# A change to a kernel

A Trainium2 kernel in raw Bass. Each change is traced through the code before it is run; then its result is given, and at the end why.

## The inputs

From the reference program:

~~~python
kernel_name = 'mk_flamingo_gated_d1_seqx_r2_81eb84'
~~~

The reference program's inputs, by name, type and shape:

~~~text
x: float32 [8, 512, 512]
ctx_1024: float32 [8, 512, 512]
g_xattn: float32 [1]
g_ffn: float32 [1]
L0_xattn_Wq_c: float32 [512, 512]
L0_xattn_bq_c: float32 [512]
L0_xattn_Wk_s: float32 [512, 512]
L0_xattn_bk_s: float32 [512]
L0_xattn_Wv_s: float32 [512, 512]
L0_xattn_bv_s: float32 [512]
L0_xattn_Wq_s: float32 [512, 512]
L0_xattn_bq_s: float32 [512]
L0_xattn_Wk_c: float32 [512, 512]
L0_xattn_bk_c: float32 [512]
L0_xattn_Wv_c: float32 [512, 512]
L0_xattn_bv_c: float32 [512]
L0_xattn_Wg: float32 [512, 1024]
L0_xattn_bg: float32 [512]
L0_ffn_router_w: float32 [512, 8]
L0_ffn_router_b: float32 [8]
L0_ffn_expert_w: float32 [8, 512, 512]
L0_ffn_expert_b: float32 [8, 512]
~~~

## The kernel

This version passes the check below. Parts that the changes do not touch are left out, as marked.

~~~python
from contextlib import ExitStack
import concourse.bass as bass
from concourse import mybir
from concourse.alu_op_type import AluOpType as ALU
F32 = mybir.dt.float32
F32R = mybir.dt.float32r
BF16 = mybir.dt.bfloat16
I32 = mybir.dt.int32
ACT = mybir.ActivationFunctionType
AX = mybir.AxisListType.X
P = 128
B, L, H, E = 8, 512, 512, 8
C = H // P
T = L // P
N = B * L
SCALE = float(H) ** -0.5
EPS = 1e-5
HI, LO = 0, 1
PASSES = ((HI, HI), (HI, LO), (LO, HI))
TILES = (N + E * (P - 1)) // P
SLOTS = E * N + TILES * P
EARLY = 20
ROWS, NORMED, PAIR, BIAS, BANK, OUT = 6, 3, 3, 7, 4, 4
LOADS = 4
SP_LOADS = 4
FIRST_LATE = 14
FILLS = 5
LINE = 16
ROWX = H + LINE
PARTS = 3
WG_S, A_X, A_C, CT, XT, WV_S, WV_C, WG_C, PAIRS = range(9)
# ... lines 32 to 36 left out
        self.sync, self.scalar, self.vector, self.gpsimd, self.tensor = sync, scalar, vector, gpsimd, tensor
def f32(ap):
# ... lines 39 to 45 stand in the diff
    x1_dram = nc.dram_tensor("x1_rows", (N + 1, ROWX), F32, kind="Internal").ap()
    x1_early = nc.dram_tensor("x1_rows_early", (N - L, ROWX), F32, kind="Internal").ap()
    list_dram = nc.dram_tensor("token_lists", (SLOTS, LINE), I32, kind="Internal").ap()
    with ExitStack() as top:
        def sb(name, shape, dt=F32):
            return top.enter_context(nc.sbuf_tensor(name, shape, dt))
# ... lines 52 to 63 left out
        k.tanh_g = sb("tanh_g", [P, 2])
        k.router_parts = sb("router_parts", [P, C, PARTS, E], BF16)
# ... lines 66 to 73 left out
        k.x1_tile = sb("x1_tile", [P, 2, H])
# ... lines 75 to 77 left out
        with nc.sbuf_tensor("pairs_as_f32", [P, 2, 2 * C * L], F32) as pairs_as_f32:
            k.pairs_as_f32 = pairs_as_f32
        k.mm_bank, k.tr_bank, k.u_bank = (
            [top.enter_context(nc.psum_tensor(f"{name}{i}", [P, 512], F32)) for i in range(n)]
            for name, n in (("mm", 2), ("tr", 2), ("u", C)))
        weights = weights_part(nc, top, k, x1_dram, list_dram,
                               dict(Wq_c=Wq_c, bq_c=bq_c, Wk_s=Wk_s, bk_s=bk_s, bv_s=bv_s, Wq_s=Wq_s,
# ... lines 85 to 91 stand in the diff
        with nc.Block(no_gpsimd_drain=True) as block:
            @block.sync
            def _(sp):
                attention.sync(sp, weights.sync(sp), experts.sync(sp))
# ... lines 96 to 107 left out
def product(pe, bank, lhsT, rhs, start=True, stop=True, before=lambda c: None):
# ... lines 109 to 116 left out
def await_count(engine, carrier, semaphore, count):
    engine.wait_ge(semaphore, count)
    engine.sem_inc(carrier, 1)
# ... lines 120 to 127 left out
    kind = name.rstrip("0123456789")
    digits = [int(x) for x in name[len(kind):]]
    return kind, 0, digits[0] if len(digits) == 2 else 0, digits[-1]
def weights_part(nc, top, k, x1_dram, list_dram, w):
    arena, ident, desk = k.arena, k.ident, k.slot_as_f32[A_C]
    bank, b_bank, row_bank = k.u_bank, k.mm_bank[0], k.tr_bank[0]
    column_bank = (k.mm_bank[0], k.tr_bank[1], k.tr_bank[1])
    def sem(name):
        return top.enter_context(nc.semaphore(name))
    place = [0]
    def on_desk(n, rows=P):
# ... lines 139 to 141 left out
    b_rows, b_cols, ones = on_desk(P, 7 * C), on_desk(4 * C), on_desk(P)
# ... lines 143 to 145 left out
    router_sb, router_rest = in_parts[:, 0], in_parts[:, 1:3]
# ... lines 147 to 153 left out
    b_loaded, small_loaded, filled, drams_filled = sem("b_loaded"), sem("small_loaded"), sem("filled"), sem("drams_filled")
# ... lines 155 to 226 left out
        def then(ins):
            done[0] += 1
            ins.then_inc(pool_chain, 1)
            pool.wait_ge(pool_chain, done[0])
# ... lines 231 to 243 left out
        then(pool.iota(list_i, pattern=[[N, E]], base=0, channel_multiplier=0))
# ... lines 245 to 256 left out
    def vector(dve):
        links = [0]
        def then(ins):
            links[0] += 1
            ins.then_inc(dve_links, 1)
            dve.wait_ge(dve_links, links[0])
        def split_router():
            rest = router_sb
            for part in range(PARTS):
                dve.tensor_copy(k.router_parts[:, :, part], rest).then_inc(router_split, 1)
                dve.wait_ge(router_split, 2 * part + 1)
                if part < PARTS - 1:
                    dve.tensor_tensor(router_rest[:, part], rest, k.router_parts[:, :, part],
                                      ALU.subtract).then_inc(router_split, 1)
                    dve.wait_ge(router_split, 2 * part + 2)
                    rest = router_rest[:, part]
        def run(step):
# ... lines 274 to 280 left out
            elif kind == "SC":
                for n in range(d + 1):
                    if i == 0:
                        ins = dve.tensor_scalar(folded[d][n], raw[d][n][:, i], column(d, n, i), None, ALU.mult)
                    else:
                        dve.wait_ge(folded_up, folded_so_far(d, n, i - 1))
                        ins = dve.scalar_tensor_tensor(folded[d][n], raw[d][n][:, i], column(d, n, i), folded[d][n],
                                                       ALU.mult, ALU.add)
                    ins.then_inc(folded_up, 1)
            elif kind == "W":
                for n in range(2):
# ... lines 292 to 309 stand in the diff
                                  ALU.subtract).then_inc(group_lo, 1)
        return run
    def tensor(pe):
        def first_matrix(i, ms):
            for n, (a, b) in enumerate(((HI, HI), (LO, HI), (HI, LO))):
# ... lines 315 to 323 left out
        def run(step):
# ... lines 325 to 339 left out
            elif kind == "FOLD":
                if i == 0:
                    pe.wait_ge(b_ready, 1)
                    for m in range(C):
                        for c in range(C):
                            last = pe.matmul(column_bank[0][:, m:m + 1], raw[0][1][:, c, m * P:(m + 1) * P],
                                             column(0, 1, c), start=c == 0, stop=c == C - 1)
                else:
                    at = i - 1
                    pe.wait_ge(folded_up, folded_so_far(at, at, C - 1))
                    pe.wait_ge(fold_read, i)
                    if at == 1:
# ... lines 352 to 357 stand in the diff
            elif kind == "WARM":
                pe.wait_ge(consts, 1)
# ... lines 360 to 362 left out
    part = Part(sync, scalar, vector, gpsimd, tensor)
    part.nat_lo, part.folded_up, part.fold_read, part.drams_filled = nat_lo, folded_up, fold_read, drams_filled
    part.group_mm, part.group_lo, part.router_split = group_mm, group_lo, router_split
    part.first_stats = first_stats
    return part
def steps_of_a_batch(first, last):
    def one(kind, rel, d, i):
        return [(kind, rel, d, i)]
    cur = lambda kind, d, i: one(kind, 0, d, i)
    prev = (lambda kind, i: one(kind, -1, 0, i)) if not first else (lambda kind, i: [])
    nxt = (lambda kind, i: one(kind, 1, 0, i)) if not last else (lambda kind, i: [])
    late = (lambda *ns: [("WT", 0, 0, n) for n in ns]) if first else (lambda *ns: [])
    load = (lambda *ks: [("EX", 0, 0, n) for n in ks]) if last else (lambda *ks: [])
    if first:
        names = """Q00 W11 SM0 Q01 W12 Q02 W13 SC00 SC01 Q03 SC02 SC03 A10 SC10 WT0 A11 SC11 SC12 FOLD1 SC13 XD0 CT0 A12
                   CT1 WT1 CT2 A13 CT3 XD1 FOLD2 XD2 XD3 AH10 AH11 AL10 S00
# ... lines 379 to 401 stand in the diff
    s += cur("S", 1, 1) + keep(1) + nxt("XD", 0) + cur("S", 1, 2) + keep(2)
    s += cur("S", 1, 3) + keep(3) + cur("NP", 1, 3) + table(0) + nxt("CD", 2) + cur("V", 1, 0) + late(13, 14)
    s += nxt("XT", 0) + load(8) + cur("PT", 1, 0) + load(9)
    s += cur("V", 1, 1) + load(10) + nxt("CD", 3) + late(15) + cur("PT", 1, 1) + table(1) + load(11, 12) + cur("U", 1, 0)
    s += load(13) + nxt("CT", 0) + nxt("XS", 1)
# ... lines 407 to 417 left out
def steps_of_the_last_gate(cur, load):
# ... lines 419 to 423 left out
    s += cur("GS", 0, 0) + [("TN", 0, 0, 0)] + load(28) + cur("GS", 0, 1) + load(29, 30)
    return s + cur("GS", 0, 2) + load(31) + [("TP", 0, 0, 0)] + cur("GS", 0, 3)
IN_PLACES = {("C", 0): (0, 1), ("C", 2): (0, 2), ("X", 2): (0, 3),
             ("C", 1): (1, 1), ("C", 3): (1, 2), ("X", 3): (1, 3),
             ("X", 0): (2, 1), ("X", 1): (2, 2)}
# ... lines 429 to 442 stand in the diff
    bg_half, tanh_g, router_parts = k.bg_half, k.tanh_g, k.router_parts
    rank_of_e, list_end = k.rank_of_e, k.list_end
    minus_half, token_ids, in_tile = k.minus_half, k.token_ids, k.in_tile
    junk, bn_x, mv_x, x1_tile = k.junk, k.bn_x, k.mv_x, k.x1_tile
    def sb(name, shape, dt=F32):
        return scope.enter_context(nc.sbuf_tensor(name, shape, dt))
    def sem(name):
        return top.enter_context(nc.semaphore(name))
# ... lines 451 to 453 left out
    probs = sb("probs", [P, T, L])
    diff = sb("diff", [P, H])
    normed = sb("normed", [P, H])
    normed_t = sb("normed_t", [P, 2, C, P], BF16)
    row_next = sb("row_next", [P, 2, T])
    bn_1 = sb("bn_1", [P, 6])
    stats_flat = sb("stats", [P, 4 * T + LINE - 4])
    stats = stats_flat[:, 0:4 * T].rearrange("p (t s) -> p t s", s=4)
# ... lines 462 to 466 left out
    logit = sb("logit", [P, T, E])
    l_max = sb("l_max", [P, T])
    l_exp = sb("l_exp", [P, T, E])
    l_pick = sb("l_pick", [P, T, E])
    l_best = sb("l_best", [P, T])
# ... lines 472 to 485 stand in the diff
    wt_loaded, wt_hi, wt_lo = [sem(f"wt_loaded{i}") for i in range(C)], sem("wt_hi"), sem("wt_lo")
    ex_loaded, ex_hi, ex_lo = [sem(f"ex_loaded{i}") for i in range(E + 1)], sem("ex_hi"), sem("ex_lo")
    q_hi, v_hi, u_hi, pt_hi, ct_hi, xt_hi = (sem(n) for n in ("q_hi", "v_hi", "u_hi", "pt_hi", "ct_hi", "xt_hi"))
    q_lo, v_lo, u_lo, pt_lo, ct_lo, xt_lo = (sem(n) for n in ("q_lo", "v_lo", "u_lo", "pt_lo", "ct_lo", "xt_lo"))
    neg_top_ready, exp_done, probs_ready = sem("neg_top_ready"), sem("exp_done"), sem("probs_ready")
# ... lines 491 to 497 stand in the diff
        sem(n) for n in ("shifted", "l_exp_done", "one_hot_ready", "ranks_read", "slots_ready", "gate_ready"))
# ... lines 499 to 501 left out
    res_loaded = [sem("res_loaded0"), sem("res_loaded1")]
    last_res_loaded = [sem(f"last_res_loaded{i}") for i in range(1, T)]
    x1_stored = [sem("x1_stored0"), sem("x1_stored1")]
    stats_stored = sem("stats_stored")
    x1_copied, stats_copied = [sem("x1_copied0"), sem("x1_copied1")], sem("stats_copied")
    dve_chain, pool_chain = sem("dve_chain"), sem("pool_chain")
    waits_passed, waits_passed_dve = sem("waits_passed_by_pool"), sem("waits_passed_by_dve")
    waits_passed_sp = sem("waits_passed_by_sp")
    def per_dir(b, d, i):
        return 8 * b + 4 * d + i + 1
    def per_batch(b, i):
        return 4 * b + i + 1
    def per_slot(b, t):
        return 2 * b + t // 2 + 1
    def tile(i):
        return slice(i * P, (i + 1) * P)
# ... lines 518 to 522 left out
        buf, nth = places[kind, t]
# ... lines 524 to 531 left out
        return in_tile[:, place_of("C", b, t), 0:H]
# ... lines 533 to 546 left out
    def keys_of(d):
        return CT if d == 0 else XT
    def queries_of(d):
        return XT if d == 0 else CT
# ... lines 551 to 560 stand in the diff
            engine.wait_ge(q_mm, per_dir(B - 1, 0 if place == A_X else 1, C - 1))
        elif place in (WV_S, WV_C, XT):
            engine.wait_ge(v_mm, per_dir(B - 1, 0 if place == WV_S else 1, T - 1))
        elif place == PAIRS:
            engine.wait_ge(u_mm, per_dir(B - 1, 1, C - 1))
        else:
            engine.wait_ge(gc_mm, 1)
        rows = expert_w[place - 1].rearrange("(c p) d -> p c d", p=P)
        halves = [slice(0, C)] if n < E - 1 else [slice(0, C // 2), slice(C // 2, C)]
        for half, cs in enumerate(halves):
            engine.dma_start(k.slot_as_f32[place][:, LO, cs], rows[:, cs]).then_inc(ex_loaded[n + half], 16)
    def tr_bank_of(step):
# ... lines 573 to 590 stand in the diff
                return gate_bank[i]
            if kind in IN_TR:
                return tr_bank_of(step)
            if kind not in IN_MM:
                return None
            self.n += 1
            return mm_bank[(self.n - 1) % 2]
    def wait_readers(pe, b, step):
        kind, rel, d, i = step
        if kind == "Q":
            pe.wait_ge(q_lo, per_dir(b + rel, d, i))
        elif kind == "V":
            pe.wait_ge(v_lo, per_dir(b + rel, d, i))
        elif kind == "S":
            pe.wait_ge(exp_done, per_dir(b + rel, d, i))
        elif kind == "PT":
            pe.wait_ge(pt_lo, per_dir(b + rel, d, i))
        elif kind in ("G", "GS"):
            pe.wait_ge(tanh_done, per_batch(b + rel, i))
        elif kind == "XT":
# ... lines 611 to 618 stand in the diff
        def rows(b, t):
            return bass.ds(b * L + t * P, P)
        def after_x(b, t):
            await_count(sp, waits_passed_sp, xt_tr, per_batch(b, t))
            await_count(sp, waits_passed_sp, x_dotted, per_batch(b, t))
        def after_c(b, t):
            await_count(sp, waits_passed_sp, c_dotted, per_batch(b, t))
        def load_x(b, t):
            buf = place_of("X", b, t)
            sp.dma_start(in_tile[:, buf, 0:H], x_rows[rows(b, t), :]).then_inc(in_loaded[buf], 16)
# ... lines 629 to 644 stand in the diff
            if not last:
                sp.dma_start(x1_early[rows(b, t), 0:H], x1_of(b, t)).then_inc(x1_copied[t % 2], 16)
        def store_stats(b, last=False):
# ... lines 648 to 664 stand in the diff
            else:
                await_count(sp, waits_passed_sp, q_mm, per_dir(b - 1, 1, C - 1))
            to = k.slot_as_f32[PAIRS if first else CT][:, LO]
            sp.dma_start(to, ctx_columns[bass.ds(b, 1)].rearrange("o (c p) l -> p (o c) l", p=P)).then_inc(ct_loaded, 16)
        def load_late(n):
            place, w = LATE[n], late_weights[n]
            if place == WG_C:
                sp.wait_ge(weights.nat_lo, 2 * C)
                sp.wait_ge(weights.fold_read, 1)
# ... lines 674 to 676 left out
        def load_next(b, first=False):
# ... lines 678 to 715 left out
        for buf, inc in ((0, 16), (1, 32), (2, 16)):
            sp.sem_inc(in_loaded[buf], inc)
# ... lines 718 to 720 left out
        load_columns_of_c(0, first=True)
# ... lines 722 to 724 left out
        load_late(LATE.index(WG_C))
# ... lines 726 to 763 stand in the diff
                experts_run(kind, i)
            elif kind == "MX":
                store_x1(B - 1, i, last=True)
            elif kind == "RK":
                store_stats(B - 1, last=True)
    def tensor(pe, weights_run, experts_run):
        weights_group_lo, weights_router_split = weights.group_lo, weights.router_split
# ... lines 771 to 777 stand in the diff
                name = f"mm{products[0] % 2}"
                bank = mm_bank[products[0] % 2]
                products[0] += 1
            if held[name]:
                ago, prev = held[name]
                wait_readers(pe, b - (before_loop - ago), prev)
            held[name] = before_loop, step
            return bank
        turn = [0]
        def transposes(bank, block_of):
            for n in range(4):
                last = pe.transpose(bank[:, tile(n)], block_of(n), ident[:])
            return last
        def run(b, steps):
            here = turn[0]
            for step in steps:
# ... lines 794 to 851 left out
                elif kind == "GC":
# ... lines 853 to 858 left out
                    if i == T - 1:
                        last.then_inc(gc_mm, 1)
                elif kind == "GS":
                    product(pe, bank[:], lambda a, c: arena[:, WG_S, a, c, tile(i)],
                            lambda p, c: q_pair[:, p, c], start=False,
                            before=lambda c: pe.wait_ge(u_lo, per_dir(b, 1, c)) if i == 0 else None
                            ).then_inc(g_mm, 1)
                elif kind == "XT":
                    pe.wait_ge(x_normed, per_batch(bb, i))
# ... lines 868 to 889 stand in the diff
                elif kind in EXPERTS_STEPS:
                    experts_run(kind, i)
                elif kind == "RK":
# ... lines 893 to 908 left out
        for step in steps_after():
# ... lines 910 to 913 left out
    def scalar(act, weights_run, experts_run):
        banks = Banks()
        run_weights, fill_lists, lists_filled = weights_run
        def run(b, steps, first=False):
            for kind, rel, d, i in steps:
                bb = b + rel
                bank = banks.take((kind, rel, d, i))
                if kind == "Q":
                    act.wait_ge(q_mm, per_dir(b, d, i))
                    if first and d == 0 and i == 0:
                        act.wait_ge(weights.fold_read, 1)
                    act.activation(q_pair[:, HI, i], bank[:], ACT.Identity,
                                   bias=c_col[:, d, i:i + 1]).then_inc(q_hi, 1)
                elif kind == "V":
                    act.wait_ge(v_mm, per_dir(b, d, i))
# ... lines 929 to 935 stand in the diff
                elif kind == "PT":
                    act.wait_ge(pt_tr, per_dir(b, d, i))
# ... lines 938 to 943 stand in the diff
                                       bias=bv_col[:, d, m:m + 1]).then_inc(u_hi, 1)
                elif kind == "KC":
                    if i == 0:
# ... lines 947 to 950 left out
                        else:
                            act.wait_ge(lg_mm, 4 * b)
# ... lines 953 to 972 left out
                elif kind in ("WT", "WH"):
                    if C <= i < C + FILLS:
                        fill_lists(i - C)
                    if LATE[i // C] == WG_C and i % C == 0:
                        act.wait_ge(weights.folded_up, C)
                    act.wait_ge(wt_loaded[i // C], 16)
                    act.activation(arena[:, LATE[i // C], HI, i % C], late_raw(i), ACT.Copy).then_inc(wt_hi, 1)
                elif kind == "XN" and not (first and rel == 0):
                    act.wait_ge(x_scaled, per_batch(bb, i))
# ... lines 982 to 1001 stand in the diff
                elif kind == "EL":
                    load_expert(act, i)
                elif kind == "EX":
                    e, c = expert_chunk(i)
                    act.wait_ge(ex_loaded[i // C + (1 if i >= E * C - C // 2 else 0)], 16)
                    act.activation(arena[:, e, HI, c], k.slot_as_f32[e][:, LO, c], ACT.Copy).then_inc(ex_hi, 1)
# ... lines 1008 to 1015 left out
        for step in steps_after():
# ... lines 1017 to 1020 left out
    def vector(dve, weights_run, experts_run):
        banks = Banks()
        chain = {"base": 0, "n": 0}
        def then(ins):
            chain["n"] += 1
            ins.then_inc(dve_chain, 1)
            dve.wait_ge(dve_chain, chain["base"] + chain["n"])
# ... lines 1028 to 1035 left out
        def low(to, bank, hi, bias=None):
# ... lines 1037 to 1039 left out
        def run(b, steps, here_first=False):
            for kind, rel, d, i in steps:
# ... lines 1042 to 1114 left out
                elif kind == "XD":
# ... lines 1116 to 1119 left out
                    dve.wait_ge(x_dotted, per_batch(bb, i))
                elif kind == "CD":
                    buf = place_of("C", bb, i)
                    dve.wait_ge(in_loaded[buf], loads_of("C", bb, i))
                    dve.tensor_tensor_reduce(out=junk[:], in0=c_of(bb, i), in1=u_row[:, 1], scale=SCALE,
                                             scalar=u_const[:, 1:2], op0=ALU.mult, op1=ALU.add,
# ... lines 1126 to 1139 stand in the diff
                    if i == 0:
                        dve.wait_ge(stats_stored, 16 * bb + 16)
                        dve.wait_ge(stats_copied, 16 * bb + 16)
                    bn_ready(dve.bn_stats(bn_1[:], x1))
# ... lines 1144 to 1159 stand in the diff
                    dve.wait_ge(ex_hi, i + 1)
                    raw = k.slot_as_f32[e][:, LO, c]
                    dve.tensor_tensor(arena[:, e, LO, c], raw, f32(arena[:, e, HI, c]), ALU.subtract).then_inc(ex_lo, 1)
                elif kind in WEIGHTS_STEPS:
                    weights_run((kind, rel, d, i))
# ... lines 1165 to 1171 stand in the diff
                    dve.tensor_tensor(logit[:], logit[:], l_max[:].unsqueeze(2).to_broadcast([P, T, E]),
                                      ALU.subtract).then_inc(shifted, 1)
                    dve.wait_ge(shifted, bb + 1)
                    then(dve.scalar_tensor_tensor(l_pick[:], logit[:], 0.0,
# ... lines 1176 to 1204 left out
        for step in steps_after():
# ... lines 1206 to 1211 left out
        def then(ins):
            chain["n"] += 1
            ins.then_inc(pool_chain, 1)
            await_count(pool, waits_passed, pool_chain, chain["base"] + chain["n"])
# ... lines 1216 to 1224 left out
        def run(b, steps, after=False):
# ... lines 1226 to 1263 left out
        for step in steps_after():
# ... lines 1265 to 1268 left out
    part = Part(sync, scalar, vector, gpsimd, tensor)
    part.listed, part.ex_lo = listed, ex_lo
# ... lines 1271 to 1283 stand in the diff
    weights = k.arena[:, 1:1 + E]
    def sem(name):
        return top.enter_context(nc.semaphore(name))
# ... lines 1287 to 1298 left out
    sums = in_u(2 * E).rearrange("p (n e) -> p n e", e=E)
# ... lines 1300 to 1304 left out
    normed = [c2s[:, 2 * H:3 * H], c2s[:, 3 * H:4 * H], q[:, 4 * H:5 * H]]
# ... lines 1306 to 1308 left out
    bias = [c2s[:, 7 * H:8 * H], q[:, 7 * H:8 * H], slot[:, 7 * H:8 * H]] + [attention.probs[:, t] for t in range(T)]
# ... lines 1310 to 1316 left out
        sem(n) for n in ("rows_normed", "rows_transposed", "rows_hi", "rows_lo", "expert_mm", "bias_added", "y_ready"))
    chain_s = sem("e_chain")
    def sync(sp):
# ... lines 1320 to 1323 left out
        def load_late_idx(group):
            first = EARLY + LOADS * group
            for n in range(first, min(first + LOADS, TILES)):
                load_idx(n)
        def load_bias(n):
            if n == 0:
                sp.wait_ge(attention.gc_mm, 1)
# ... lines 1331 to 1337 stand in the diff
                sp.wait_ge(e_out, n - BIAS + 1)
            e = sp.value_load(expert_i[0:1, bass.ds(n, 1)], min_val=0, max_val=E - 1)
            sp.dma_start(bias[n % BIAS], expert_b[bass.ds(e, 1), :].rearrange("o d -> (o d)").partition_broadcast(P)
                         ).then_inc(bias_loaded[n % BIAS], 16)
        def run(kind, i):
            if kind == "IX":
                if i == 0:
                    sp.wait_ge(starts_ready, 1)
                    sp.wait_ge(attention.listed, 16 * T * (B - 1))
# ... lines 1347 to 1440 left out
        def then(ins):
            links[0] += 1
            ins.then_inc(chain_s, 1)
            dve.wait_ge(chain_s, links[0])
# ... lines 1445 to 1528 left out
    def tensor(pe):
# ... lines 1530 to 1539 left out
        def run(kind, i):
            if kind == "TP":
                transpose_rows(0)
            elif kind == "T":
# ... lines 1544 to 1552 left out
                if i < BANK:
                    pe.wait_ge(attention.nd_used, 4 * B - BANK + i + 1)
# ... lines 1555 to 1561 left out
_INS = ["x", "ctx_1024", "g_xattn", "g_ffn", "L0_xattn_Wq_c", "L0_xattn_bq_c", "L0_xattn_Wk_s", "L0_xattn_bk_s",
# ... lines 1563 to 1569 stand in the diff
    from concourse import mybir as _mybir
# ... lines 1571 to 1578 left out
        args.append(nc.dram_tensor(name, a.shape, _mybir.dt.from_np(a.dtype), kind="ExternalInput").ap())
# ... lines 1580 to 1583 left out
~~~

## The check

Each version is built for the chip and then run in the instruction-level simulator with its race detector on. The run must end, and the outputs must be finite and agree with the reference within bounds. A version can fail by a data race, a semaphore race, a deadlock, NaN or inf, wrong values, a read of memory that it has not written, or a refusal by the build. The simulator fills memory that was never written with NaN and refuses most reads of bytes that still belong to an earlier tile. The race detector takes semaphore waits and drains, with what follows from them, as order. Queue order serves between TensorE's matmuls and transposes, except in the row-tile case below; on another engine it does not order a compute instruction's write after an earlier compute instruction's read, whatever the distance. It also counts as data races, when nothing orders them, two engines on one PSUM bank and 32-partition quadrant, reads included; two matmuls from different row tiles of one tiling mode into one bank and quadrant; and two Pool instructions in which different Q7 cores both read or both write the same 16 partitions, the cores being counted from each operand's start partition. A wait on an engine's compute instruction covers its earlier compute instructions. Most reads of SBUF or PSUM bytes last written under another tensor's name are refused, padding included.

## Change 1, to the kernel above

~~~diff
--- before.py
+++ after.py
@@ -39,7 +39,7 @@
     return ap.bitcast(F32)
 def gated_attention_and_experts(nc, x, ctx_in, g_xattn, g_ffn, Wq_c, bq_c, Wk_s, bk_s, bv_s,
                                 Wq_s, bq_s, Wk_c, bk_c, bv_c, bg, router_w, router_b,
-                                expert_w, expert_b, ctx_columns, Wv_s_columns, Wv_c_columns, Wg_columns, out):
+                                expert_w, expert_b, x_columns, ctx_columns, Wv_s_columns, Wv_c_columns, Wg_columns, out):
     x_rows = x.rearrange("b l h -> (b l) h")
     c_rows = ctx_in.rearrange("b l h -> (b l) h")
     out_rows = out.rearrange("b l h -> (b l) h")
@@ -85,7 +85,7 @@
                                         bq_s=bq_s, Wk_c=Wk_c, bk_c=bk_c, bv_c=bv_c, bg=bg, g_xattn=g_xattn,
                                         g_ffn=g_ffn, router_w=router_w, router_b=router_b))
         with ExitStack() as scope:
-            attention = attention_part(nc, scope, top, k, x_rows, c_rows, ctx_columns, x1_dram, x1_early, list_dram,
+            attention = attention_part(nc, scope, top, k, x_rows, c_rows, x_columns, ctx_columns, x1_dram, x1_early, list_dram,
                                        expert_w, (Wv_s_columns, Wv_c_columns, Wg_columns[0:H, :],
                                                   Wg_columns[H:2 * H, :]), weights)
         experts = experts_part(nc, top, k, x1_dram, x1_early, list_dram, out_rows, expert_b, attention)
@@ -292,18 +292,20 @@
                     dve.wait_ge(nat_hi, 8 * d + 2 * i + n + 1)
                     dve.tensor_tensor(pair[d][n][:, LO, i], raw[d][n][:, i], f32(pair[d][n][:, HI, i]),
                                       ALU.subtract).then_inc(nat_lo, 1)
-            elif kind == "SM":
-                dve.wait_ge(scalars_ready, 1)
-                split_router()
             elif kind == "FOLD":
                 dve.wait_ge(fold_mm, i + 1)
                 if i != 1:
                     ins = dve.tensor_copy(k.c_col[:, i // 2], column_bank[i][:, 0:C])
+                if i == 1:
+                    sums = column_bank[i][:, 2 * C:2 * C + E].unsqueeze(1).to_broadcast([P, C, E])
+                    then(dve.scalar_tensor_tensor(router_sb, sums, -1.0 / H, router_sb, ALU.mult, ALU.add))
                 if i != 0:
                     dve.tensor_scalar(k.u_const[:, i - 1:i], column_bank[i][:, C:C + 1], SCALE, None, ALU.mult)
                     ins = dve.tensor_copy(k.u_row[:, i - 1], row_bank[:])
                 ins.then_inc(fold_read, 1)
                 dve.wait_ge(fold_read, i + 1)
+                if i == 1:
+                    split_router()
             elif kind in ("AE", "AL"):
                 dve.wait_ge(group_hi, C * d + i + 1)
                 dve.tensor_tensor(arena[:, A_X + d, LO, i], bank[i][:], f32(arena[:, A_X + d, HI, i]),
@@ -352,6 +354,10 @@
                         for m in range(C):
                             pe.matmul(column_bank[i][:, m:m + 1], folded[1][1][:, m * P:(m + 1) * P], ones[:, 0:1],
                                       start=True, stop=True)
+                    if at == 0:
+                        pe.wait_ge(scalars_ready, 1)
+                        for c in range(C):
+                            pe.matmul(column_bank[i][:, 2 * C:2 * C + E], ones, router_sb[:, c], start=c == 0, stop=c == C - 1)
                     pe.matmul(column_bank[i][:, C:C + 1], ones, b_const[:, at:at + 1], start=True, stop=True)
                     last = pe.matmul(row_bank[:], ones, folded[at][0], start=True, stop=True)
                 last.then_inc(fold_mm, 1)
@@ -379,23 +385,23 @@
                    AL11 WH2 S01 WL2 WH3 S02 WL3 S03 NP03"""
         s = [step_of(name) for name in names.split()]
     else:
-        s = cur("Q", 0, 0) + cur("Q", 0, 1) + cur("Q", 0, 2)
-        s += prev("M", 0) + prev("M", 1) + prev("MX", 0) + prev("MX", 1) + prev("BS", 0)
-        s += cur("Q", 0, 3) + prev("BS", 1) + prev("M", 2) + prev("M", 3) + prev("NM", 0) + prev("NM", 1)
+        s = cur("Q", 0, 0) + prev("XR", 0) + prev("XR", 1) + cur("Q", 0, 1) + prev("XR", 2) + prev("XR", 3)
+        s += cur("Q", 0, 2) + prev("M", 0) + prev("M", 1) + prev("MX", 0) + prev("MX", 1) + prev("BS", 0)
+        s += cur("Q", 0, 3) + prev("BS", 1) + prev("M", 2) + prev("M", 3)
         s += cur("S", 0, 0) + cur("S", 0, 1) + prev("MX", 2)
         s += cur("S", 0, 2) + prev("MX", 3) + cur("S", 0, 3) + cur("NP", 0, 3)
     opened = (lambda names: [step_of(name) for name in names.split()]) if first else (lambda names: [])
     s += prev("NT", 0) + prev("BS", 2) + cur("V", 0, 0) + opened("AE12") + cur("PT", 0, 0) + opened("AE13")
-    s += prev("NR", 0) + cur("V", 0, 1) + prev("BS", 3) + opened("CD0")
+    s += prev("NR", 0) + prev("NT", 1) + cur("V", 0, 1) + prev("BS", 3) + opened("CD0")
     s += load(0)
-    s += prev("LG", 0) + late(4) + cur("U", 0, 0) + prev("LR", 0) + prev("NM", 2) + cur("PT", 0, 1) + opened("CD1") + prev("NT", 1)
-    s += prev("NR", 1) + cur("V", 0, 2) + cur("PT", 0, 2) + opened("CD2") + late(5) + load(1) + cur("U", 0, 1) + prev("LG", 1)
-    s += prev("LR", 1) + prev("NM", 3) + late(6) + cur("V", 0, 3) + cur("PT", 0, 3) + opened("CD3") + load(2) + prev("NT", 2)
-    s += cur("U", 0, 2) + prev("NR", 2) + late(7) + cur("U", 0, 3) + late(8) + prev("LG", 2) + prev("LR", 2)
+    s += prev("LG", 0) + late(4) + cur("U", 0, 0) + prev("NR", 1) + cur("PT", 0, 1) + opened("CD1") + prev("NT", 2)
+    s += prev("LG", 1) + cur("V", 0, 2) + prev("NR", 2) + cur("PT", 0, 2) + opened("CD2") + late(5) + load(1)
+    s += cur("U", 0, 1) + prev("NT", 3) + prev("LG", 2) + late(6) + cur("V", 0, 3) + prev("NR", 3) + cur("PT", 0, 3)
+    s += opened("CD3") + load(2) + prev("LG", 3) + cur("U", 0, 2) + prev("LR", 3) + late(7) + cur("U", 0, 3) + late(8)
     table = (lambda i: one("TB", 0, 0, i)) if last else (lambda i: [])
-    s += cur("Q", 1, 0) + prev("NT", 3) + late(9, 10) + prev("NR", 3) + load(3) + nxt("CD", 0)
+    s += cur("Q", 1, 0) + late(9, 10) + load(3) + nxt("CD", 0)
     s += cur("Q", 1, 1) + late(11) + load(4) + nxt("CD", 1) + nxt("XS", 0)
-    s += cur("Q", 1, 2) + prev("LG", 3) + late(12) + prev("LR", 3) + prev("RT", 0) + load(5)
+    s += cur("Q", 1, 2) + late(12) + prev("RT", 0) + load(5)
     s += cur("Q", 1, 3) + load(6, 7)
     keep = lambda *ns: [("KC", 0, 0, n) for n in ns]
     s += nxt("XN", 0) + cur("S", 1, 0) + prev("RK", 0) + keep(0)
@@ -429,14 +435,14 @@
 IN_PLACES_FIRST = {("C", 0): (0, 2), ("C", 3): (0, 3), ("C", 1): (1, 3), ("C", 2): (2, 2)}
 IN_LOADS = (3, 3, 2)
 def steps_after():
-    names = """GA5 T0 M0 M1 MX0 MX1 T1 BS0 M2 M3 T2 NM0 BS1 MX2 T3 NT0 NM1 MX3 BS2 T4 NR0 BS3 T5 LG0 LR0 NT1 NM2 NR1
-               T6 LG1 LR1 NT2 NM3 NR2 T7 LG2 LR2 NT3 NR3 T8 LG3 LR3 RT0 IW0 T9 RK0 T10 TB3 RS1
-               T11 TB4 RS2 T12 TB5 RS3 TB6 LI0"""
-    names = names.split() + [f"T{n}" for n in range(13, TILES)] + ["END0"]
+    names = """GA5 XR0 T0 XR1 XR2 T1 XR3 M0 M1 MX0 MX1 T2 BS0 NT0 M2 M3 MX2 MX3 T3 NR0 BS1 T4 LG0 NT1 NR1 BS2
+               T5 LG1 NT2 NR2 BS3 T6 LG2 NT3 NR3 T7 LG3 LR3 RT0 IW0 T8 RK0 T9 TB3 RS1
+               T10 TB4 RS2 T11 TB5 RS3 TB6 LI0"""
+    names = names.split() + [f"T{n}" for n in range(12, TILES)] + ["END0"]
     return [(name.rstrip("0123456789"), 0, 0, int(name.lstrip("ABCDEFGHIJKLMNOPQRSTUVWXYZ"))) for name in names]
 EXPERTS_STEPS = ("TB", "GA", "IW", "TN", "TP", "T", "LI", "END")
 EXPERT_ORDER = (A_X, WV_S, A_C, CT, XT, WV_C, PAIRS, WG_C)
-def attention_part(nc, scope, top, k, x_rows, c_rows, ctx_columns, x1_dram, x1_early, list_dram, expert_w,
+def attention_part(nc, scope, top, k, x_rows, c_rows, x_columns, ctx_columns, x1_dram, x1_early, list_dram, expert_w,
                    late_weights, weights):
     arena, ident, ones_bf, before_bf = k.arena, k.ident, k.ones_bf, k.before_bf
     u_row, u_const, c_col, bv_col = k.u_row, k.u_const, k.c_col, k.bv_col
@@ -472,14 +478,15 @@
     one_hot = sb("one_hot", [P, T, E], BF16)
     slot_i = sb("slot_i", [P, T], I32)
     kept = (normed[:], diff[:], normed_t[:].rearrange("p n c t -> p (n c t)").bitcast(F32), x1_tile[:, 1])
-    def part_of_rows(i, part):
-        if part < 2:
-            return normed_t[:, part]
-        return (normed, diff)[i % 2][:, 0:H // 2].bitcast(BF16).rearrange("p (c t) -> p c t", c=C)
+    thirds = [h for whole in (normed_t[:].rearrange("p n c t -> p (n c t)"), normed[:].bitcast(BF16), diff[:].bitcast(BF16))
+              for h in (whole[:, 0:L], whole[:, L:2 * L])]
+    def part_of_x1t(b, i, part):
+        buf = 0 if isinstance(b, int) and b == B - 1 else i % 2
+        return thirds[PARTS * buf + part]
     mm_bank, tr_bank, u_bank = k.mm_bank, k.tr_bank, k.u_bank
     gate_bank = mm_bank + tr_bank
     q_mm, v_mm, s_mm, u_mm, g_mm = sem("q_mm"), sem("v_mm"), sem("s_mm"), sem("u_mm"), sem("g_mm")
-    pt_tr, xt_tr, m_tr, nt_tr = sem("pt_tr"), sem("xt_tr"), sem("m_tr"), sem("nt_tr")
+    pt_tr, xt_tr, m_tr = sem("pt_tr"), sem("xt_tr"), sem("m_tr")
     ct_loaded = sem("ct_loaded")
     lg_mm, rk_mm, gc_mm = sem("lg_mm"), sem("rk_mm"), sem("gc_mm")
     lg_read = sem("lg_read")
@@ -491,7 +498,7 @@
     tanh_done, kept_ready, nd_ready, nd_used, mix_done = (
         sem(n) for n in ("tanh_done", "kept_ready", "nd_ready", "nd_used", "mix_done"))
     nt_first, nt_rest, nt_second, nt_third = (sem(n) for n in ("nt_first", "nt_rest", "nt_second", "nt_third"))
-    x1_done, x1_stats, normed_ready = sem("x1_done"), sem("x1_stats"), sem("normed_ready")
+    x1_done, x1_stats, x1t_done = sem("x1_done"), sem("x1_stats"), sem("x1t_done")
     x_scaled, x1_scaled = sem("x_scaled"), sem("x1_scaled")
     x_stats, x_normed, x_dotted, c_dotted = sem("x_stats"), sem("x_normed"), sem("x_dotted"), sem("c_dotted")
     shifted, l_exp_done, one_hot_ready, ranks_read, slots_ready, gate_ready = (
@@ -551,10 +558,18 @@
     def expert_chunk(n):
         return EXPERT_ORDER[n // C], n % C
     slot_of_gs = k.slot_as_f32[WG_S][:].rearrange("p a c h -> p (a c h)")
+    def is_last(b):
+        return isinstance(b, int) and b == B - 1
     def x1_of(b, i):
-        if isinstance(b, int) and b == B - 1 and i > 0:
-            return slot_of_gs[:, (OUT + i - 1) * H:(OUT + i) * H]
-        return x1_tile[:, i % 2]
+        return diff[:] if is_last(b) and i % 2 == 0 else x1_tile[:, i % 2]
+    def residual_of(b, i):
+        if not is_last(b):
+            return k.slot_as_f32[PAIRS][:, LO, i]
+        return slot_of_gs[:, (OUT + i - 1) * H:(OUT + i) * H] if i > 0 else x1_tile[:, 0]
+    def x1t_of(b, i):
+        return residual_of(b, i) if is_last(b) else k.pairs_as_f32[:, 1, i * L:(i + 1) * L]
+    def rest_of(b, i):
+        return residual_of(b, i) if is_last(b) else k.pairs_as_f32[:, 1, (C + i) * L:(C + i + 1) * L]
     def load_expert(engine, n):
         place = EXPERT_ORDER[n]
         if place in (A_X, A_C, CT):
@@ -573,18 +588,18 @@
         kind, rel, d, i = step
         if kind == "XT" and rel == 0 and i == T - 1:
             return mm_bank[1]
-        if kind == "M" or kind in ("NT", "XT") and rel == 0:
+        if kind == "M" or kind == "XT" and rel == 0:
             return tr_bank[i % 2]
         return tr_bank[0 if kind in ("PT", "RK") else 1]
     IN_MM = ("Q", "V", "S", "G")
-    IN_TR = ("PT", "XT", "M", "NT", "RK")
+    IN_TR = ("PT", "XT", "M", "RK")
     class Banks:
         def __init__(self):
             self.n = 0
         def take(self, step):
             kind, rel, d, i = step
-            if kind in ("NR", "LR"):
-                return tr_bank_of(("NT", rel, d, i))
+            if kind == "LR":
+                return tr_bank_of(("LG", rel, d, i))
             if kind == "MX":
                 return tr_bank_of(("M", rel, d, i))
             if kind == "GS":
@@ -611,8 +626,8 @@
             pe.wait_ge(xt_lo, per_batch(b + rel, i))
         elif kind == "M":
             pe.wait_ge(x1_done, per_batch(b + rel, i))
-        elif kind == "NT":
-            pe.wait_ge(lg_read, per_batch(b + rel, i))
+        elif kind == "LG":
+            pe.wait_ge(lg_read, b + rel + 1)
         elif kind == "RK":
             pe.wait_ge(ranks_read, b + rel + 1)
     def sync(sp, weights_run, experts_run):
@@ -629,16 +644,10 @@
         def load_c(b, t):
             buf = place_of("C", b, t)
             sp.dma_start(c_of(b, t), c_rows[rows(b, t), :]).then_inc(in_loaded[buf], 16)
-        def load_residual(b, t):
-            await_count(sp, waits_passed_sp, x1_stored[t % 2], 16 * (per_slot(b, t) - 1))
-            await_count(sp, waits_passed_sp, x1_copied[t % 2], 16 * (per_slot(b, t) - 1))
-            await_count(sp, waits_passed_sp, normed_ready, per_batch(b, t) - 2)
-            sp.dma_start(x1_tile[:, t % 2], x_rows[rows(b, t), :]).then_inc(res_loaded[t % 2], 16)
-        def load_first_residual(b):
-            sp.dma_start(x1_tile[:, 0], x_rows[rows(b, 0), :]).then_inc(res_loaded[0], 16)
-        def load_residual_after_the_mix(b):
-            await_count(sp, waits_passed_sp, mix_done, 4 * b + 4)
-            sp.dma_start(x1_tile[:, 1], x_rows[rows(b, 1), :]).then_inc(res_loaded[1], 16)
+        def load_residual(b):
+            await_count(sp, waits_passed_sp, u_mm, per_dir(b, 1, C - 1))
+            sp.dma_start(k.slot_as_f32[PAIRS][:, LO], x_columns[bass.ds(b, 1)].rearrange("o (c p) l -> p (o c) l", p=P)
+                         ).then_inc(res_loaded[0], 16)
         def store_x1(b, t, last=False):
             sp.wait_ge(x1_done, per_batch(b, t))
             sp.dma_start(x1_dram[rows(b, t), 0:H], x1_of(b, t)).then_inc(x1_stored[t % 2], 16)
@@ -648,17 +657,13 @@
             def to(dram):
                 return dram[bass.ds(b * L, L), H:ROWX].rearrange("(t p) s -> p t s", p=P)
             sp.wait_ge(gate_ready, b + 1)
-            sp.wait_ge(normed_ready, 4 * b + 4)
+            sp.wait_ge(x1_scaled, 4 * b + 4)
             sp.dma_start(to(x1_dram), stats_lines).then_inc(stats_stored, 16)
             if not last:
                 sp.dma_start(to(x1_early), stats_lines).then_inc(stats_copied, 16)
         def end_batch(b):
-            store_x1(b, 0)
-            store_x1(b, 1)
-            load_residual(b, 2)
-            load_residual(b, 3)
-            store_x1(b, 2)
-            store_x1(b, 3)
+            for t in range(T):
+                store_x1(b, t)
         def load_columns_of_c(b, first=False):
             if first:
                 sp.wait_ge(weights.group_mm, C)
@@ -726,38 +731,36 @@
         load_late(LATE.index(WV_C))
         load_late(LATE.index(WG_S))
         load_next(1, first=True)
-        sp.wait_ge(weights.drams_filled, 16 * FILLS)
-        load_first_residual(0)
         load_rest_of_c(1)
         load_columns_of_c(1)
         load_rest_of_x(1)
+        load_residual(0)
         with sp.Fori(1, B - 1) as b:
             load_next(b + 1)
-            load_residual_after_the_mix(b - 1)
             end_batch(b - 1)
-            load_residual(b, 0)
             load_rest_of_c(b + 1)
             store_stats(b - 1)
             load_columns_of_c(b + 1)
             load_rest_of_x(b + 1)
-        load_residual_after_the_mix(B - 2)
+            load_residual(b)
         store_x1(B - 2, 0)
         store_x1(B - 2, 1)
-        load_residual(B - 2, 2)
-        load_residual(B - 2, 3)
         load_expert(sp, 0)
         store_x1(B - 2, 2)
         store_x1(B - 2, 3)
-        load_residual(B - 1, 0)
         for n in range(1, SP_LOADS):
             load_expert(sp, n)
         store_stats(B - 2)
         for n in range(EARLY // LOADS):
             experts_run("IX", n)
         experts_run("BIAS", 0)
-        sp.wait_ge(g_mm, 4 * B)
-        for t in range(1, T):
-            sp.dma_start(x1_of(B - 1, t), x_rows[rows(B - 1, t), :]).then_inc(last_res_loaded[t - 1], 16)
+        for stored in (x1_stored[0], x1_copied[0]):
+            sp.wait_ge(stored, 16 * 2 * (B - 1))
+        for c in range(C):
+            if c == 1:
+                sp.wait_ge(g_mm, 4 * B)
+            loaded = last_res_loaded[c - 1] if c > 0 else res_loaded[1]
+            sp.dma_start(residual_of(B - 1, c), x_columns[B - 1, c * P:(c + 1) * P, :]).then_inc(loaded, 16)
         for step in steps_after():
             kind, i = step[0], step[3]
             if kind in EXPERTS_STEPS:
@@ -771,7 +774,7 @@
         held = {"mm0": None, "mm1": None, "tr0": None, "tr1": None}
         products = [0]
         def take(b, step, before_loop):
-            if step[0] in IN_TR:
+            if step[0] in IN_TR or step[0] == "LG":
                 bank = tr_bank_of(step)
                 name = "mm1" if bank is mm_bank[1] else "tr0" if bank is tr_bank[0] else "tr1"
             else:
@@ -868,22 +871,20 @@
                     transposes(bank, lambda n: x_of(bb, i)[:, tile(n)]).then_inc(xt_tr, 1)
                 elif kind == "M":
                     if i == 0:
-                        pe.wait_ge(mix_done, 4 * bb + 4)
-                    transposes(bank, lambda n: probs[:, n, tile(i)]).then_inc(m_tr, 1)
-                elif kind == "NT":
-                    pe.wait_ge(normed_ready, per_batch(bb, i))
-                    transposes(bank, lambda n: (normed, diff)[i % 2][:, tile(n)]).then_inc(nt_tr, 1)
+                        pe.wait_ge(x1t_done, 4 * bb + 4)
+                    transposes(bank, lambda n: x1t_of(bb, n)[:, tile(i)]).then_inc(m_tr, 1)
                 elif kind == "LG":
-                    bank = tr_bank_of(("NT", rel, d, i))
+                    bank = take(b, step, here) if i == 0 else tr_bank_of(step)
                     pe.wait_ge(nt_third, per_batch(bb, i))
                     if i == 0 and here < 2:
                         pe.wait_ge(weights_router_split, 2 * PARTS - 1)
-                    for c in range(C):
+                    for t in range(T):
                         for part in range(PARTS):
-                            n = PARTS - part
-                            last = pe.matmul(bank[:, 0:n * E], part_of_rows(i, part)[:, c],
-                                             router_parts[:, c, 0:n].rearrange("p n e -> p (n e)"),
-                                             start=c == 0 and part == 0, stop=c == C - 1 and part == PARTS - 1)
+                            n, to = PARTS - part, PARTS * E * t
+                            last = pe.matmul(bank[:, to:to + n * E], part_of_x1t(bb, i, part)[:, tile(t)],
+                                             router_parts[:, i, 0:n].rearrange("p n e -> p (n e)"),
+                                             start=i == t == part == 0,
+                                             stop=i == C - 1 and t == T - 1 and part == PARTS - 1)
                     last.then_inc(lg_mm, 1)
                 elif kind in WEIGHTS_STEPS:
                     weights_run(step)
@@ -929,7 +930,7 @@
                     act.activation(v_pair[:, i % 2, HI], bank[:], ACT.Copy).then_inc(v_hi, 1)
                 elif kind == "S":
                     if d == 0 and i == 0 and not first:
-                        act.wait_ge(m_tr, 4 * b)
+                        act.wait_ge(x1t_done, 4 * b)
                     act.wait_ge(neg_top_ready, per_dir(b, d, i))
                     act.activation(probs[:, i], bank[:], ACT.Exp, bias=neg_top[:, d, i:i + 1], scale=SCALE,
                                    accum_out=p_sum[:, d, i:i + 1]).then_inc(exp_done, 1)
@@ -938,6 +939,8 @@
                     act.activation(pt_pair[:, i % 2, HI], bank[:], ACT.Copy).then_inc(pt_hi, 1)
                 elif kind == "U" and i == T - 1:
                     to = c2s_pair if d == 0 else q_pair
+                    if d == 0 and not first:
+                        act.wait_ge(nt_third, 4 * b)
                     for m in range(C):
                         act.wait_ge(u_mm, per_dir(b, d, m))
                         act.activation(to[:, HI, m], u_bank[m][:], ACT.Identity,
@@ -982,20 +985,25 @@
                     rows, stat = x_of(bb, i), x_stat_of(bb, i)
                     act.activation(rows, rows, ACT.Identity, bias=stat[:, 1:2],
                                    scale=stat[:, 2:3]).then_inc(x_normed, 1)
-                elif kind == "NM":
-                    act.wait_ge(x1_scaled, per_batch(bb, i))
+                elif kind == "MX":
+                    act.wait_ge(m_tr, per_batch(bb, i))
                     if i > 1:
-                        act.wait_ge(lg_mm, per_batch(bb, i) - 2)
-                    act.activation((normed, diff)[i % 2][:], x1_of(bb, i), ACT.Identity, bias=stats[:, i, 1:2],
-                                   scale=stats[:, i, 2:3]).then_inc(normed_ready, 1)
+                        act.wait_ge(x1_stats, per_batch(bb, i) - 2)
+                    if not is_last(bb):
+                        act.wait_ge(x1_stored[i % 2], 16 * (per_slot(bb, i) - 1))
+                        act.wait_ge(x1_copied[i % 2], 16 * (per_slot(bb, i) - 1))
+                    elif i > 1:
+                        act.wait_ge(x1_stored[i % 2], 16 * (per_slot(bb, i) - 1))
+                    act.activation(x1_of(bb, i), bank[:], ACT.Copy).then_inc(x1_done, 1)
                 elif kind == "NT":
-                    act.wait_ge(nt_tr, per_batch(bb, i))
-                    act.activation(part_of_rows(i, 0), bank[:].rearrange("p (c t) -> p c t", c=C),
-                                   ACT.Copy).then_inc(nt_first, 1)
+                    act.wait_ge(x1t_done, 4 * bb + 4)
+                    before = 1 if is_last(bb) else 2
+                    if i >= before:
+                        act.wait_ge(lg_mm, per_batch(bb, i) - before)
+                    act.activation(part_of_x1t(bb, i, 0), x1t_of(bb, i), ACT.Copy).then_inc(nt_first, 1)
                 elif kind == "NR":
                     act.wait_ge(nt_rest, per_batch(bb, i))
-                    act.activation(part_of_rows(i, 1), bank[:].rearrange("p (c t) -> p c t", c=C),
-                                   ACT.Copy).then_inc(nt_second, 1)
+                    act.activation(part_of_x1t(bb, i, 1), rest_of(bb, i), ACT.Copy).then_inc(nt_second, 1)
                 elif kind == "RK":
                     act.wait_ge(shifted, bb + 1)
                     act.activation(l_exp[:], logit[:], ACT.Exp).then_inc(l_exp_done, 1)
@@ -1126,14 +1134,15 @@
                                              accum_out=(row_const if here_first and rel == 0 else row_next)[:, 1, i:i + 1]
                                              ).then_inc(c_dotted, 1)
                     dve.wait_ge(c_dotted, per_batch(bb, i))
-                elif kind == "MX":
-                    if isinstance(bb, int) and bb == B - 1 and i > 0:
-                        dve.wait_ge(last_res_loaded[i - 1], 16)
+                elif kind == "XR":
+                    if is_last(bb):
+                        dve.wait_ge(last_res_loaded[i - 1] if i > 0 else res_loaded[1], 16)
                     else:
-                        dve.wait_ge(res_loaded[i % 2], 16 * per_slot(bb, i))
-                    dve.wait_ge(m_tr, per_batch(bb, i))
-                    x1 = x1_of(bb, i)
-                    dve.scalar_tensor_tensor(x1, bank[:], tanh_g[:, 0:1], x1, ALU.mult, ALU.add).then_inc(x1_done, 1)
+                        dve.wait_ge(res_loaded[0], 16 * (bb + 1))
+                        dve.wait_ge(g_mm, 4 * bb + 4)
+                    dve.wait_ge(mix_done, per_batch(bb, i))
+                    dve.scalar_tensor_tensor(x1t_of(bb, i), probs[:, i], tanh_g[:, 0:1], residual_of(bb, i),
+                                             ALU.mult, ALU.add).then_inc(x1t_done, 1)
                 elif kind == "BS":
                     x1 = x1_of(bb, i)
                     dve.wait_ge(x1_done, per_batch(bb, i))
@@ -1144,16 +1153,17 @@
                     dve.bn_aggr(stats[:, i, 0:2], bn_1[:]).then_inc(x1_stats, 1)
                     dve.wait_ge(x1_stats, per_batch(bb, i))
                 elif kind == "NT":
-                    rows = bank[:].rearrange("p (c t) -> p c t", c=C)
                     dve.wait_ge(nt_first, per_batch(bb, i))
-                    dve.tensor_tensor(rows, rows, part_of_rows(i, 0), ALU.subtract).then_inc(nt_rest, 1)
+                    if is_last(bb):
+                        dve.wait_ge(m_tr, 4 * bb + 4)
+                    dve.tensor_tensor(rest_of(bb, i), x1t_of(bb, i), part_of_x1t(bb, i, 0), ALU.subtract).then_inc(nt_rest, 1)
                 elif kind == "NR":
                     dve.wait_ge(nt_second, per_batch(bb, i))
-                    dve.tensor_tensor(part_of_rows(i, 2), bank[:].rearrange("p (c t) -> p c t", c=C),
-                                      part_of_rows(i, 1), ALU.subtract).then_inc(nt_third, 1)
+                    dve.tensor_tensor(part_of_x1t(bb, i, 2), rest_of(bb, i), part_of_x1t(bb, i, 1),
+                                      ALU.subtract).then_inc(nt_third, 1)
                 elif kind == "LR":
                     dve.wait_ge(lg_mm, per_batch(bb, i))
-                    dve.reduce_sum(logit[:, i], bank[:, 0:PARTS * E].rearrange("p (n e) -> p e n", n=PARTS),
+                    dve.reduce_sum(logit[:], bank[:, 0:T * PARTS * E].rearrange("p (t n e) -> p t e n", t=T, n=PARTS),
                                    axis=AX).then_inc(lg_read, 1)
                 elif kind == "EX":
                     e, c = expert_chunk(i)
@@ -1165,7 +1175,9 @@
                 elif kind in EXPERTS_STEPS:
                     experts_run(kind, i)
                 elif kind == "RT":
-                    dve.wait_ge(lg_read, 4 * bb + 4)
+                    dve.wait_ge(lg_read, bb + 1)
+                    dve.wait_ge(x1_scaled, 4 * bb + 4)
+                    then(dve.tensor_tensor(logit[:], logit[:], stats[:, :, 2].unsqueeze(2).to_broadcast([P, T, E]), ALU.mult))
                     then(dve.tensor_tensor(logit[:], logit[:], k.router_b[:].unsqueeze(1).to_broadcast([P, T, E]),
                                            ALU.add))
                     then(dve.reduce_max(l_max[:], logit[:], axis=AX))
@@ -1271,13 +1283,13 @@
     part.x1_stored, part.stats_stored = x1_stored, stats_stored
     part.x1_copied, part.stats_copied = x1_copied, stats_copied
     part.tiles_read = (xt_tr, x_dotted, c_dotted)
-    part.m_tr, part.probs = m_tr, probs
+    part.x1t_done, part.probs = x1t_done, probs
     part.gc_mm, part.g_mm, part.tanh_done, part.nd_used = gc_mm, g_mm, tanh_done, nd_used
     part.q_pair, part.c2s_pair = (pair[:].rearrange("p a c l -> p (a c l)") for pair in (q_pair, c2s_pair))
     part.slot_of_gs = slot_of_gs
     part.mm_bank, part.u_bank = mm_bank, u_bank
     return part
-DVE_LINKS = 42
+DVE_LINKS = 43
 POOL_LINKS = 16
 def experts_part(nc, top, k, x1_dram, x1_early, list_dram, out_rows, expert_b, attention):
     ident, list_start, list_end, tile_no = k.ident, k.list_start, k.list_end, k.tile_no
@@ -1331,7 +1343,7 @@
             elif n == 1:
                 sp.wait_ge(attention.g_mm, 4 * B)
             elif n == 3:
-                sp.wait_ge(attention.m_tr, 4 * B)
+                sp.wait_ge(attention.x1t_done, 4 * B)
             elif n < BIAS:
                 pass
             else:
@@ -1563,7 +1575,7 @@
         "L0_xattn_bv_s", "L0_xattn_Wq_s", "L0_xattn_bq_s", "L0_xattn_Wk_c", "L0_xattn_bk_c",
         "L0_xattn_bv_c", "L0_xattn_bg", "L0_ffn_router_w", "L0_ffn_router_b",
         "L0_ffn_expert_w", "L0_ffn_expert_b"]
-_INS_BY_COLUMNS = ["ctx_1024", "L0_xattn_Wv_s", "L0_xattn_Wv_c", "L0_xattn_Wg"]
+_INS_BY_COLUMNS = ["x", "ctx_1024", "L0_xattn_Wv_s", "L0_xattn_Wv_c", "L0_xattn_Wg"]
 def kernel(**inputs):
     import numpy as _np
     import concourse.bacc as _bacc
~~~

### Trace

1. Hunks in order.
 - Signature, call and `_INS_BY_COLUMNS` gain `x_columns`.
 - Weights DVE and PE: `SM` goes. `FOLD` 1 sums `router_sb` into `column_bank[1][:, 8:16]`, subtracts the mean, then splits.
 - Step lists: `XR` is new, `NM` goes. `NT`, `NR`, `LG`, `LR` move, in the batch list and in `steps_after`; `MX` and `BS` move in `steps_after` only.
 - Buffers: `part_of_x1t` over `normed_t`, `normed`, `diff`. `x1t_of` and `rest_of` use `pairs_as_f32[:, 1]`; the residual uses slot `PAIRS` LO. The last batch uses `slot_of_gs`, `x1_tile[:, 0]`, `diff`.
 - PSUM: `LG` takes `tr_bank[1]` for all four i; `NT` takes none.
 - SP: residual loads by column; the `drams_filled` wait goes.
 - PE: `M` transposes `x1t_of`; `LG` accumulates over i.
 - ACT: `MX` is now here; `NT` and `NR` copy from SBUF; `S` and `U` get other waits.
 - DVE: `XR`, `NT`, `NR`, `LR`, `RT`; `DVE_LINKS` 43. Bias load 3 waits on `x1t_done`.

2. Router mean. `ones` times `router_sb[:, c]` over four c gives column sums, and `-1.0 / H` times them is added to `router_sb`. PE waits `scalars_ready`, and DVE waits `fold_mm` at 2, so the in-place write follows PE's read. `split_router` gives 3 + 2 = 5 increments, and PE waits for `2 * PARTS - 1` = 5. This closes.

3. `LG` accumulation. Does clearing the bank once suffice? `start=i == t == part == 0` holds for one matmul only. The Trainium skill's PSUM page says such a matmul clears the written bits of the whole bank on the quadrants written, and that later writes overwrite where the bit is clear. Columns 24t to 24t+23 are disjoint by t, up to 96. In the batch list M3 (also `tr_bank[1]`) comes before LG0, and `XT` of the next batch waits `lg_read` at one per batch. LR3 reads 96 columns after `lg_mm` reaches 4. It closes.

4. Chain count. `RT` adds one `then` on the multiply by `stats[:, :, 2]`, so 42 becomes 43. The multiply waits `x1_scaled` at `4 * bb + 4`. The Pool lines that raise `x1_scaled` are left out.

5. `XR` in the loop, bb = 0 in batch 1. It waits `res_loaded[0]` at 16, `g_mm` at 4 and `mix_done` at 1 to 4. S00 of batch 1 on ACT waits `x1t_done` at 4 before it overwrites `probs`. V and PT on ACT come after that wait, so slot `PAIRS` is not overwritten under XR. U with d = 0 waits `nt_third` at 4, and ACT has passed `m_tr` in MX3. The exact placement of the pair tensors is left out.

6. ACT `MX` in the loop, batch 1, bb = 0. MX2 waits `x1_stats` at 3 - 2 = 1, raised by BS0 on DVE. MX3 waits at 4 - 2 = 2, raised by BS1. The list has `MX 0, MX 1, BS 0`, then `Q 0 3, BS 1, M 2, M 3`, then MX2, then MX3. BS1 precedes both NT0 and MX3, and DVE needs only Q, XR and BS work to reach it. No cycle in batch 1 or in a middle one; batch B-1 with rel = -1 uses the same list.

7. Stores. MX(b, 2) waits `x1_stored[0]` at 16(2b + 1), which is the store of tile 0; the store of tile 2 is issued only after `x1_done` of tile 2, so two of them do not mix. For the last batch SP waits 16 · 14 = 224 on `x1_stored[0]` and `x1_copied[0]` before it loads `x1_tile[:, 0]`. Its earlier `store_stats(B - 2)` waits `x1_scaled`, which by its use follows the statistics. MX(B-1, 1) writes `x1_tile[:, 1]` with no store wait of its own; the guard would be in the `KC` lines, which are left out.

8. The removed `drams_filled` wait. Could a fill still read a buffer that is overwritten later? The fill sources and `lists_filled` are left out, so this stays open without weight.

9. `steps_after`, bb = B-1 = 7, walked per engine. The printed list runs `... M0 M1 MX0 MX1 T2 BS0 NT0 M2 M3 MX2 MX3 T3 NR0 BS1 T4 ...`.
 - ACT in this stretch: MX0, MX1, NT0, MX2, MX3, NR0.
 - DVE: BS0, NT0, NR0, BS1.
 - DVE NT0 waits `nt_first` at 29, given by ACT NT0, and `m_tr` at 32. PE M2 and M3 need `x1_done` of tiles 0 and 1 for their banks, both given, so M3 completes. NT0 passes.
 - ACT MX2 waits `x1_stats` at 31 - 2 = 29: BS0 gives it (28 before this batch). It also waits `x1_stored[0]` at 16 · 15, the store of tile 0, which SP can make. Passes.

10. ACT MX3 next. `if i > 1: act.wait_ge(x1_stats, per_batch(bb, i) - 2)` has `per_batch(7, 3)` = 32, so it waits for 30. The 30th increment comes from `dve.bn_aggr(...).then_inc(x1_stats, 1)` in BS1. Can DVE reach BS1? NR0 stands before it: `dve.wait_ge(nt_second, per_batch(bb, i))` waits for 29. Batches 0 to 6 gave 28, and the 29th is raised by ACT's NR0 activation. ACT's NR0 stands after MX3 in the same list.

11. Can anything break this ring? The printed `x1_stats` increment is only in BS on DVE, and `nt_second` only in NR on ACT. ACT and DVE both go through `for step in steps_after()`, and the Trainium skill's PSUM page calls both queues strict FIFO, so neither passes a waiting step. T2 and T3 belong to the experts and raise neither of these. The loop order of step 6, with BS1 ahead of both NT0 and MX3, is what this tail lacks.

12. Weighing. The open points of steps 4, 5, 7 and 8 lie in omitted lines, and none is shown to fail. The ring of steps 9 to 11 holds on every schedule: ACT stands at MX3 with `x1_stats` at 29, DVE stands at NR0 with `nt_second` at 28. The run is expected to reach the tail after the last gate and stop there for ever.

Verdict before the run: it deadlocks (chance of passing: 4 in 100).

### Result

The version deadlocked.

~~~text
DeadlockException: Deadlock detected!
simulate(): machine quiescent with 6 timeline(s) still parked — deadlock:
  Core 0: ACT waits for DVE, DVE waits for ACT.
  The program has branches, so an instruction said to be still to come may never run.
  Core 0: ACT is stuck at I-2163 (EventSemaphore, just before kernel.py:997): x1_stats (Sem179) is 29 and must be >= 30. DVE I-3762 (BNStatsAggregate, kernel.py:1153) would add 1, but comes 8 instructions after I-3749, where DVE is stuck; 2 more instructions would add to it.
  Core 0: DVE is stuck at I-3749 (TensorTensor, kernel.py:1515): rows_hi (Sem247) is 4 and must be >= 5. ACT I-2166 (Activation, kernel.py:1437) would add 1, but comes 2 instructions after I-2163, where ACT is stuck; 34 more instructions would add to it.
  Core 0: PE is stuck at I-7491 (EventSemaphore, just before kernel.py:1549): rows_normed (Sem245) is 5 and must be >= 6. ACT I-2169 (Activation, kernel.py:1433) would add 1, but comes 4 instructions after I-2163, where ACT is stuck; 33 more instructions would add to it.
  Core 0: SP is stuck at I-733 (DMACopy, kernel.py:653): x1_done (Sem178) is 31 and must be >= 32. ACT I-2164 (Activation, kernel.py:997) would add 1, but comes 1 instruction after I-2163, where ACT is stuck.
  Core 0: PL is stuck at I-4539 (RegisterMove, just before kernel.py:1406): y_ready (Sem251) is 3 and must be >= 4. DVE I-3755 (TensorScalarPtr, kernel.py:1528) would add 1, but comes 4 instructions after I-3749, where DVE is stuck; 35 more instructions would add to it.
~~~

## Trying a fix

Step 10 found the late BS1: ACT at MX3 has `x1_stats` 29 and needs 30. DVE stops earlier than stated, in T3, with `rows_hi` 4 against 5, due from ACT after MX3. BS1 must precede both MX3 and T3, as before MX3 in the batch list.

~~~diff
--- before.py
+++ after.py
@@ -436,5 +436,5 @@
 IN_LOADS = (3, 3, 2)
 def steps_after():
-    names = """GA5 XR0 T0 XR1 XR2 T1 XR3 M0 M1 MX0 MX1 T2 BS0 NT0 M2 M3 MX2 MX3 T3 NR0 BS1 T4 LG0 NT1 NR1 BS2
+    names = """GA5 XR0 T0 XR1 XR2 T1 XR3 M0 M1 MX0 MX1 T2 BS0 NT0 M2 M3 MX2 BS1 MX3 T3 NR0 T4 LG0 NT1 NR1 BS2
                T5 LG1 NT2 NR2 BS3 T6 LG2 NT3 NR3 T7 LG3 LR3 RT0 IW0 T8 RK0 T9 TB3 RS1
                T10 TB4 RS2 T11 TB5 RS3 TB6 LI0"""
~~~

BS1 needs only `x1_done` at 30, which MX1 gives, and DVE NT0 before it needs `nt_first` 29 and `m_tr` 32, both free of MX3. So `x1_stats` reaches 30 and MX3 runs before T3. No count changes. The remaining risk is a hidden fault: the `KC` guards of `x1_tile`, the left-out Pool lines, or numbers that only a finished run compares. That keeps the forecast moderate. Chance of passing: 70 in 100.

The patched version passed the check.

The run confirms that BS1 ahead of MX3 ends the deadlock and that the open doubts raise no fault in the check; the patched version was not run on a chip. The patch cures the fault and adds no wait; it puts DVE's BS1 ahead of T3 and NR0. "BS1 must precede both MX3 and T3" is too strong on both counts: MX3 moved behind BS1 would let T3 stay ahead, and BS1 directly after MX3 but before T3 would do too, since MX3 gives DVE no work. "BS1 needs only `x1_done` at 30" guesses at the left-out `bn_ready`.

## Why change 1 failed

The deciding rule is in the code and the message, with the Trainium skill's PSUM page, which calls the ScalarE and VectorE queues strict FIFO: a wait may not stand ahead of work that the awaited increment needs. Before the change MX ran on DVE, as BS did, and had no `x1_stats` wait, and the tail had BS1 ahead of MX2 and T3. The change gave ACT's MX3 that wait and moved BS1 behind T3 and NR0. A chip would hang too (not run): the ring involves only semaphores and program order.

The trace in hindsight. The forecast was right, and step 10 decided it by setting ACT's MX3 against the late BS1. Step 12's "DVE stands at NR0 with `nt_second` at 28" is false: DVE stopped before that, at a wait of the experts' tile, very likely T3. Step 11 set T3 aside because it raises neither semaphore; it overlooked that T3 is itself a DVE wait on ACT, and that ring closes first. The NR0 ring is real but not reached. Step 9 likewise lists the engines' work without T2 and T3. The doubts in steps 4, 5, 7 and 8 rested on left-out lines; the patched version keeps all that code, so the check raises no fault there.

To carry over. When a step gains a wait on another engine's semaphore, or the step that raises it moves, walk every shared step list, the tail too, and include the interleaved steps of other parts, which can close the ring earlier.
